# A change to a kernel

A Trainium2 kernel in raw Bass. Each change is traced through the code before it is run; then its result is given, and at the end why.

## The inputs

From the reference program:

~~~python
kernel_name = 'mk_xattn_ffn_d1_seqx_r2_58cb96'
~~~

The reference program's inputs, by name, type and shape:

~~~text
x: float32 [2, 2048, 512]
ctx_768: float32 [2, 77, 384]
L0_xattn_Wq: float32 [512, 512]
L0_xattn_bq: float32 [512]
L0_xattn_Wk: float32 [384, 512]
L0_xattn_bk: float32 [512]
L0_xattn_Wv: float32 [384, 512]
L0_xattn_bv: float32 [512]
L0_xattn_Wo: float32 [512, 512]
L0_xattn_bo: float32 [512]
L0_ffn_U1: float32 [512, 128]
L0_ffn_V1: float32 [128, 2048]
L0_ffn_b1: float32 [2048]
L0_ffn_U2: float32 [2048, 128]
L0_ffn_V2: float32 [128, 512]
L0_ffn_b2: float32 [512]
~~~

## The kernel

This version passes the check below. Parts that the changes do not touch are left out, as marked.

~~~python
import concourse.bass as bass
from concourse import mybir
from contextlib import ExitStack
F32 = mybir.dt.float32
F32R = mybir.dt.float32r
ALU = mybir.AluOpType
ACT = mybir.ActivationFunctionType
AX = mybir.AxisListType
P = 128
B, S, D = 2, 2048, 512
KV, CKV = 77, 384
H = 16
DH = D // H
GH = P // DH
G = H // GH
GW = GH * KV
HKV = H * KV
NCH = -(-HKV // P)
KD = D // P
KC = CKV // P
R, FF = 128, 2048
NFF = FF // P
EPS = 1e-5
CLAMP = 10000.0
SCALE = DH ** -0.5
PIECES = [(h, c) for h in range(H) for c in range(NCH) if c * P < (h + 1) * KV and (c + 1) * P > h * KV]
def head_at(q):
    return (q % G) * GH + q // G
NP = len(PIECES)
TA = 256
NA = B * S // TA
TPB = S // P
TB = 512
UB = TB // P
NB = B * S // TB
def num(j, b, d=0):
    return 2 * j + (b + d)
def there(total, j, b, d):
    return not isinstance(j, int) or 0 <= 2 * j + b + d < total
def shift(j, b, d):
    return j + (b + d) // 2, (b + d) % 2
def is_block(n, j, b):
    return isinstance(j, int) and 2 * j + b == n
def until(eng, sem, value):
    if not isinstance(value, int) or value > 0:
        eng.wait_ge(sem, value)
def pairs(total, body):
    for j in range(total // 2 + 1):
        body(j)
def xattn_ffn(nc, x, ctx, wq, bq, wk, bk, wv, bv, wo, bo, u1, v1, b1, u2, v2, b2, out):
    x_t = x.rearrange("b (t p) d -> (b t) p d", p=P)
    y_dram = nc.dram_tensor("y_between", [B * S, D], F32).ap()
# ... lines 53 to 56 left out
    with stack:
        def sb(name, shape, dt=F32):
            return stack.enter_context(nc.sbuf_tensor(name, shape, dt))
        def sem(name):
            return stack.enter_context(nc.semaphore(name))
# ... lines 62 to 72 left out
        q2t = sb("q2t_r", [P, 2, TB], F32R)
        ot = sb("ot_r", [P, 2, G, TA], F32R)
        u2_r = sb("u2_r", [P, 2, NFF, R], F32R)
        hs = sb("hs_r", [P, 4, 2, TB], F32R)
        z2t = wqo_r[:, 0:2 * KD * TB].rearrange("p (h k t) -> p h k t", h=2, k=KD)
        u1_r = zt_t[:, 0:2 * KD * R].rearrange("p (h k n) -> p h k n", h=2, k=KD)
        v2_r = zt_t[:, 2 * KD * R:2 * KD * R + 2 * D].rearrange("p (h n) -> p h n", h=2)
# ... lines 80 to 122 left out
        bank = [stack.enter_context(nc.psum_tensor(f"bank{i}", [P, 512], F32)) for i in range(4, 8)]
        ps_s = stack.enter_context(nc.psum_tensor("ps_s", [P, 4, 512], F32))
        B4, B5, B6, B7 = bank
        z_bank = lambda j, b, u: B6 if u == 0 else B7 if is_block(2, j, b) or is_block(3, j, b) else B4
        z2_bank = lambda j, b, t: (B4[:, :], ps_s[:, 0, :])[t % 2] if is_block(0, j, b) else B6[:, :]
        o2_bank = lambda j, b, t: (B7[:, :], B6[:, :], ps_s[:, 0, :], ps_s[:, 1, :])[t if is_block(NB - 1, j, b) else 0]
# ... lines 129 to 131 left out
        y_out = [sem(f"y_out{i}") for i in range(4)]
# ... lines 133 to 135 left out
        in_ffn, v_placed = sem("in_ffn"), sem("v_placed")
# ... lines 137 to 150 left out
        ffn_hi = [sem(f"ffn_hi_{n}") for n in ("u1", "v1", "v2", "u2")]
        ffn_lo = [sem(f"ffn_lo_{n}") for n in ("u1", "v1", "v2", "u2")]
        in_y = [sem(f"in_y{i}") for i in range(2)]
        outs = [sem(f"outs{i}") for i in range(2)]
# ... lines 155 to 157 left out
            sem(n) for n in ("z2t_full", "z2t_hi", "z2t_lo", "p1_full", "p1_hi", "p1_lo"))
        h_lo_last = sem("h_lo_last")
        h_full, h_gelu, h_hi, h_hi_odd, h_lo, h_lo_odd, u2_done, q2_hi, q2_lo, o2_full, o2_done = (
            sem(n) for n in ("h_full", "h_gelu", "h_hi", "h_hi_odd", "h_lo", "h_lo_odd", "u2_done", "q2_hi", "q2_lo",
                             "o2_full", "o2_done"))
        PASSES = ((0, 0), (0, 1), (1, 0))
        def tile_row(j, b, u):
            return 2 * j + (b * TPB + u)
        def piece_rows(h, c):
            first, end = max(h * KV, c * P), min((h + 1) * KV, (c + 1) * P)
            return first - c * P, first - h * KV, end - first
        block = stack.enter_context(nc.Block())
        wq_half = lambda w, half: w[:, :, half * D // 2:(half + 1) * D // 2]
        TURNS, DOWNS = (4, 6, 8, 10), (5, 7, 9, 11)
        ADDS, STATS, NORMS = (1, 5, 9, 13), (5, 7, 9, 10), (12, 13, 14, 15)
        EARLY = 4
        def final(j, b, c):
            return is_block(NB - 1, j, b) and c == NFF - 1
        def early(j, b, c):
            return is_block(0, j, b) and c < EARLY
        @block.sync
        def _(sp):
            def held(value):
                return value if isinstance(value, int) else sp.snap(value)
            def load_x(j, b):
                jj, bb = j, b
                for u in range(2):
                    k = 2 * bb + u
                    row = held(tile_row(jj, bb, u))
                    until(sp, z_done, 2 * (2 * jj + bb - 2) + u + 1)
                    sp.dma_start(xa[:, k, :], x_t[row, :, :]).then_inc(in_x[k], 16)
            sp.dma_start(ctx_f, ctx.rearrange("b k c -> k b c")).then_inc(in_ctx, 16)
# ... lines 190 to 200 left out
            sp.wait_ge(zeroed, 1)
            for q, (h, c) in enumerate(PIECES):
                p0, kv0, n = piece_rows(h, c)
                sp.dma_start(vrows[p0:p0 + n, :, q, :],
                             v_f[kv0:kv0 + n, :, head_at(h) * DH:(head_at(h) + 1) * DH]).then_inc(v_placed, 16)
                if q == NP // 2:
                    load_x(2, 0)
            def load_ffn():
                sp.wait_ge(k_full, 1)
                sp.dma_start(v1_f, v1).then_inc(in_ffn, 16)
                sp.dma_start(u2_f, u2.rearrange("(k p) n -> p k n", p=P)).then_inc(in_ffn, 16)
                sp.dma_start(u1_f, u1.rearrange("(k p) n -> p k n", p=P)).then_inc(in_ffn, 16)
                sp.dma_start(v2_f, v2).then_inc(in_ffn, 16)
            def load_y(j, b):
                until(sp, outs[b], 16 * UB * (j - 1))
                if is_block(2, j, b):
                    sp.wait_ge(ffn_lo[3], 1)
                sp.dma_start(y_of(j, b), y_b[j + b * (S // TB), :, :, :]).then_inc(in_y[b], 16)
            def body(j):
                for b in range(2):
                    if is_block(0, j, b):
                        sp.wait_ge(wo_lo, 1)
                    if is_block(3, j, b):
                        load_ffn()
                    if there(NA, j, b, 3) and not (is_block(0, j, b) or is_block(1, j, b)):
                        load_x(*shift(j, b, 3))
                    if is_block(NA - 2, j, b):
                        for k in range(2):
                            sp.wait_ge(y_out[k], 16 * (TB // TA))
                        sp.wait_ge(z_done, 2 * NA)
                        load_y(0, 0)
                    if is_block(NA, j, b):
                        for k in range(2, 4):
                            sp.wait_ge(y_out[k], 16 * (TB // TA))
                        sp.wait_ge(ffn_lo[1], 1)
                        load_y(0, 1)
                    if there(NA, j, b, -2):
                        for u in range(2):
                            k = 2 * b + u
                            row = held(tile_row(j - 1, b, u))
                            sp.wait_ge(y_done, 2 * num(j, b, -2) + u + 1)
                            sp.dma_start(y_t[row, :, :], xb[:, k, :]).then_inc(y_out[k], 16)
                    if there(NA, j, b, 0):
                        for u in range(2):
                            k = 2 * b + u
                            row = held(tile_row(j, b, u))
                            until(sp, y_out[k], 16 * j)
                            sp.dma_start(xb[:, k, :], x_t[row, :, :]).then_inc(in_xb[k], 16)
            pairs(NA, body)
            for k in range(4):
                sp.wait_ge(y_out[k], 16 * (NA // 2))
            def body2(j):
                for b in range(2):
                    if there(NB, j, b, 2):
                        load_y(j + 1, b)
                    if there(NB, j, b, -1):
                        jj, bb = shift(j, b, -1)
                        for t in range(UB):
                            row = UB * jj + (bb * TPB + t)
                            sp.wait_ge(o2_done, UB * num(j, b, -1) + t + 1)
                            sp.dma_start(out_t[row, :, :], y_of(jj, bb)[:, t, :])\
                              .then_inc(outs[bb], 16)
            for j in range(NB // 2 + 1):
                body2(j)
            for b in range(2):
                sp.wait_ge(outs[b], 16 * UB * (NB // 2))
        @block.gpsimd
        def _(pool):
            pool.memset(ident[:, :], 0.0).then_inc(const_ready, 1)
# ... lines 270 to 274 left out
            def rstd_of(j, b):
                n = 2 * j + b
                pool.wait_ge(mv_done, 2 * n + 2)
                until(pool, z_done, 2 * n - 2)
                pool.tensor_tensor(var_e[:, 2 * b:2 * b + 2], mv[:, 2 * b:2 * b + 2, 1], eps_c[:, 0:2],
                                   ALU.add).then_inc(var_done, 1)
                pool.wait_ge(var_done, n + 1)
                pool.tensor_tensor(rstd[:, 2 * b:2 * b + 2], var_e[:, 2 * b:2 * b + 2], mhalf[:, 0:2],
                                   ALU.pow).then_inc(rstd_done, 1)
# ... lines 284 to 286 left out
            pool.tensor_tensor(wq_half(wq_r[:, 1, :, :], 1), wq_half(wq_f, 1),
                               wq_half(wq_r[:, 0, :, :], 1).bitcast(F32), ALU.subtract).then_inc(wq_lo_pool, 1)
            rstd_of(0, 1)
            pool.wait_ge(wo_hi, 1)
            pool.tensor_tensor(wo_r[:, 1, :, :], wo_f, wo_r[:, 0, :, :].bitcast(F32),
                               ALU.subtract).then_inc(wo_lo, 1)
            def heads(t, k):
                return t[:, k, 0:HKV].rearrange("p (h w) -> p h w", h=H)
            def subtract_max(j, b, u):
                k = 2 * b + u
                pool.wait_ge(s_max, 2 * num(j, b) + u + 1)
                pool.tensor_tensor(heads(sc, k), heads(sc, k),
                                   smax[:, k, :].unsqueeze(2).broadcast_to([P, H, KV]),
                                   ALU.subtract).then_inc(s_sub, 1)
            def normalise(j, b, u):
                k = 2 * b + u
                pool.wait_ge(s_rec, 2 * num(j, b) + u + 1)
                pool.tensor_tensor(heads(sc, k), heads(sc, k),
                                   rsum[:, k, :].unsqueeze(2).broadcast_to([P, H, KV]),
                                   ALU.mult).then_inc(s_norm, 1)
            def x_plus_bo(j, b, u):
                k = 2 * b + u
                if is_block(0, j, b) and u == 0:
                    pool.wait_ge(in_bo, 16)
                pool.wait_ge(in_xb[k], 16 * (j + 1))
                pool.tensor_tensor(xb[:, k, :], xb[:, k, :], bias_row[:, :], ALU.add).then_inc(xb_done, 1)
            def rstd2_of(j, b):
                n = 2 * j + b
                pool.wait_ge(mv2, UB * (n + 1))
                until(pool, z2_done, UB * n)
                pool.tensor_tensor(var_b[:, :, 0], mv_b[:, :, 1], eps_c[:, :], ALU.add).then_inc(var2, 1)
                pool.wait_ge(var2, n + 1)
                pool.tensor_tensor(rstd_b[:, :, 0], var_b[:, :, 0], mhalf[:, :], ALU.pow).then_inc(rstd2, 1)
            def body(j):
                for b in range(2):
                    if there(NA, j, b, -1):
                        normalise(*shift(j, b, -1), 1)
                    if is_block(1, j, b):
                        rstd_of(1, 1)
                    if there(NA, j, b, 0):
                        subtract_max(j, b, 0)
                    if is_block(NA - 1, j, b):
                        rstd2_of(0, 0)
                    if there(NA, j, b, -1):
                        x_plus_bo(*shift(j, b, -1), 0)
                        x_plus_bo(*shift(j, b, -1), 1)
                    if is_block(0, j, b):
                        rstd_of(1, 0)
                        normalise(0, 0, 0)
                    if there(NA, j, b, 0):
                        subtract_max(j, b, 1)
                        if not is_block(0, j, b):
                            normalise(j, b, 0)
                    if there(NA, j, b, 3) and not is_block(0, j, b):
                        rstd_of(*shift(j, b, 3))
            pairs(NA, body)
            def y_plus_b2(j, b, t):
                if is_block(0, j, b) and t == 0:
                    pool.wait_ge(in_b2, 16)
                pool.wait_ge(z2_done, UB * (2 * j + b) + t + 1)
                y = y_of(j, b)[:, t, :]
                pool.tensor_tensor(y, y, bias_row[:, :], ALU.add).then_inc(yb_done, 1)
            rstd2_of(0, 1)
            def body2(j):
                for b in range(2):
                    for c in range(NFF):
                        if c % 2 and there(NB, j, b, 0) and not final(j, b, c):
                            pool.wait_ge(h_hi_odd, 8 * num(j, b) + c // 2 + 1)
                            pool.tensor_tensor(hs[:, c % 4, 1, :], hg[:, c % 4, :],
                                               hs[:, c % 4, 0, :].bitcast(F32), ALU.subtract)\
                                .then_inc(h_lo_odd, 1)
                        if c == 11 and there(NB, j, b, 2):
                            rstd2_of(j + 1, b)
                        if c in ADDS and there(NB, j, b, 0):
                            y_plus_b2(j, b, ADDS.index(c))
            for j in range(NB // 2 + 1):
                body2(j)
        @block.scalar
        def _(act):
            for row, v in ((0, bq), (G, bk), (2 * G, b1)):
                n = v.shape[0] // P
                act.dma_start(bias_f[row:row + n, :], v.rearrange("(g p) -> g p", p=P)).then_inc(in_bias, 16)
            act.dma_start(bias_row[:, :], bv.partition_broadcast(P)).then_inc(in_bv, 16)
            def turned_z(j, b):
                n = 2 * j + b
                for u in range(2):
                    bk_ = z_bank(j, b, u)
                    act.wait_ge(zt_full, 2 * n + u + 1)
                    act.activation(zt[:, 0, :, u * P:(u + 1) * P],
                                   bk_[:, :].rearrange("p (k t) -> p k t", k=KD), ACT.Copy).then_inc(zt_hi, 1)
            def q_copy(j, b, half):
                n = 2 * j + b
                act.wait_ge(q_full, 2 * n + half + 1)
                for i in range(2):
                    g = 2 * half + i
                    last = act.activation(qt[:, b, g, :], B4[:, i * TA:(i + 1) * TA], ACT.Identity,
                                          bias=bq_c[:, g:g + 1])
                last.then_inc(q_done, 1)
            for half in range(2):
                act.wait_ge(in_wq[half], 16)
                act.activation(wq_half(wq_r[:, 0, :, :], half), wq_half(wq_f, half), ACT.Copy).then_inc(wq_hi, 1)
                if half == 0:
                    turned_z(0, 0)
            act.wait_ge(bias_ready, 1)
            q_copy(0, 0, 0)
            act.wait_ge(in_wo, 16)
            act.activation(wo_r[:, 0, :, :], wo_f, ACT.Copy).then_inc(wo_hi, 1)
            q_copy(0, 0, 1)
            turned_z(0, 1)
            def copy_probs(j, b, u, parts):
                s = 2 * (2 * j + b) + u
                for part in parts:
                    c0, bk_ = 4 * part, (B5, B6, B5)[part]
                    nch = min(4, NCH - c0)
                    act.wait_ge(pt_full, 3 * s + (part + 1))
                    act.activation(pt[:, c0:c0 + nch, u * P:(u + 1) * P],
                                   bk_[:, 0:nch * P].rearrange("p (c t) -> p c t", c=nch),
                                   ACT.Copy).then_inc(pt_copied, 1)
            def exponent(j, b, u):
                k = 2 * b + u
                act.wait_ge(s_sub, 2 * num(j, b) + u + 1)
                act.activation(sc[:, k, 0:HKV], sc[:, k, 0:HKV], ACT.Exp).then_inc(s_exp, 1)
            def heads_high(j, b):
                n = 2 * j + b
                for half, bk_ in ((0, B5), (1, B6)):
                    act.wait_ge(pv_full, 2 * n + half + 1)
                    act.activation(ot[:, 0, 2 * half:2 * half + 2, :],
                                   bk_[:, :].rearrange("p (g t) -> p g t", g=2), ACT.Copy).then_inc(ot_hi, 1)
            def ffn_high(i):
                hi, src = ((u1_r[:, 0, :, :], u1_f), (v1_r[:, 0, :], v1_f), (v2_r[:, 0, :], v2_f),
                           (u2_r[:, 0, :, :], u2_f))[i]
                act.activation(hi, src, ACT.Copy).then_inc(ffn_hi[i], 1)
            def turned_z2(j, b, t):
                act.wait_ge(z2t_full, UB * (2 * j + b) + t + 1)
                act.activation(z2t[:, 0, :, t * P:(t + 1) * P],
                               z2_bank(j, b, t).rearrange("p (k t) -> p k t", k=KD),
                               ACT.Copy).then_inc(z2t_hi, 1)
            def p1_high(j, b):
                act.wait_ge(p1_full, 2 * j + b + 1)
                act.activation(p1t[:, b, 0, :], p1_bank(j, b)[:, :], ACT.Copy).then_inc(p1_hi, 1)
            def body(j):
                for b in range(2):
                    before, after = there(NA, j, b, -1), there(NA, j, b, 1)
                    for u in range(2):
                        if before:
                            copy_probs(*shift(j, b, -1), u, (0, 1))
                        if is_block(NA, j, b) and u == 0:
                            ffn_high(1)
                            p1_high(0, 0)
                        if after:
                            q_copy(*shift(j, b, 1), u)
                        if before:
                            copy_probs(*shift(j, b, -1), u, (2,))
                        if u == 0 and is_block(0, j, b):
                            act.wait_ge(v_copied, 2)
                            act.dma_start(bias_row[:, :], bo.partition_broadcast(P)).then_inc(in_bo, 16)
                        if u == 0 and there(NA, j, b, 0):
                            exponent(j, b, 0)
                    if there(NA, j, b, 2):
                        turned_z(j + 1, b)
                    if is_block(NA - 2, j, b):
                        act.wait_ge(q_full, 2 * NA)
                        act.wait_ge(in_ffn, 4 * 16)
                        ffn_high(0)
                        ffn_high(2)
                        ffn_high(3)
                    if is_block(NA - 1, j, b):
                        turned_z2(0, 0, 0)
                        turned_z2(0, 0, 1)
                    if there(NA, j, b, 0):
                        exponent(j, b, 1)
                    if is_block(NA, j, b):
                        gelu(0, 0, 0)
                        gelu(0, 0, 1)
                        act.wait_ge(xb_done, 2 * NA)
                        act.dma_start(bias_row[:, :], b2.partition_broadcast(P)).then_inc(in_b2, 16)
                    if before:
                        heads_high(*shift(j, b, -1))
                    if is_block(NA, j, b):
                        gelu(0, 0, 2)
                        gelu(0, 0, 3)
                    if is_block(NA - 1, j, b):
                        turned_z2(0, 0, 2)
                        turned_z2(0, 0, 3)
            def gelu(j, b, c):
                n = NFF * num(j, b) + c
                act.wait_ge(h_full, n + 1)
                if not isinstance(j, int) or n >= 4:
                    if c % 2:
                        act.wait_ge(h_lo_odd, 8 * num(j, b) + (c + 1) // 2 - 2)
                    else:
                        act.wait_ge(h_lo, 8 * num(j, b) + c // 2 - 1)
                act.activation(hg[:, c % 4, :], ps_s[:, c % 4, :], ACT.Gelu_apprx_tanh,
                               bias=b1_c[:, c:c + 1]).then_inc(h_gelu, 1)
            pairs(NA, body)
            def q2_high(j, b):
                act.wait_ge(u2_done, NFF * (2 * j + b + 1))
                act.activation(q2t[:, 0, :], (B4, B5)[b][:, :], ACT.Copy).then_inc(q2_hi, 1)
            def body2(j):
                for b in range(2):
                    for c in range(NFF):
                        if there(NB, j, b, 0):
                            n = NFF * num(j, b) + c
                            if not early(j, b, c):
                                gelu(j, b, c)
                            if c % 2:
                                if not isinstance(j, int) or n >= 4:
                                    act.wait_ge(u2_done, n - 3)
                                act.wait_ge(h_gelu, n + 1)
                                act.activation(hs[:, c % 4, 0, :], hg[:, c % 4, :], ACT.Copy)\
                                   .then_inc(h_hi_odd, 1)
                        if c == 3 and there(NB, j, b, -1):
                            q2_high(*shift(j, b, -1))
                        if c in TURNS and there(NB, j, b, 1):
                            turned_z2(*shift(j, b, 1), TURNS.index(c))
                        if c == 13 and there(NB, j, b, 1):
                            p1_high(*shift(j, b, 1))
            for j in range(NB // 2 + 1):
                body2(j)
        @block.vector
        def _(dve):
            def norm_stats(j, b, u):
                k = 2 * b + u
                n = 2 * (2 * j + b) + u
                dve.wait_ge(in_x[k], 16 * (j + 1))
                until(dve, z_done, n - 3)
                dve.bn_stats(stats[:, k, :], xa[:, k, :]).then_inc(stats_done, 1)
                dve.wait_ge(stats_done, n + 1)
                dve.memset(stall[:, :], 0.0)
                dve.bn_aggr(mv[:, k, :], stats[:, k, :]).then_inc(mv_done, 1)
            def norm_z(j, b):
                n = 2 * j + b
                dve.wait_ge(rstd_done, n + 1)
                for u in range(2):
                    k = 2 * b + u
                    until(dve, zt_full, 2 * n + u - 1)
                    dve.tensor_scalar(z[:, u, :], xa[:, k, :], mv[:, k, 0:1], rstd[:, k:k + 1],
                                      ALU.subtract, ALU.mult).then_inc(z_done, 1)
            def turned_z(j, b):
                n = 2 * j + b
                for u in range(2):
                    bk_ = z_bank(j, b, u)
                    dve.wait_ge(zt_hi, 2 * n + u + 1)
                    dve.tensor_tensor(zt[:, 1, :, u * P:(u + 1) * P],
                                      bk_[:, :].rearrange("p (k t) -> p k t", k=KD),
                                      zt[:, 0, :, u * P:(u + 1) * P].bitcast(F32),
                                      ALU.subtract).then_inc(zt_lo, 1)
            def v_sum(b):
                dve.wait_ge(v_full, b + 1)
                dve.tensor_tensor(v_f[:, b, :], (B5, B7)[b][0:KV, :], bias_row[0:KV, :],
                                  ALU.add).then_inc(v_copied, 1)
            dve.wait_ge(ctx_turned, 1)
            dve.tensor_copy(once[:, 0:KC * B * KV], B7[:, 0:KC * B * KV]).then_inc(ctx_copied, 1)
            dve.wait_ge(bias_turned, 1)
            dve.tensor_copy(bias_c[:, :], B5[:, 0:2 * G + NFF]).then_inc(bias_ready, 1)
            norm_stats(0, 0, 0)
            norm_stats(0, 0, 1)
            norm_z(0, 0)
            dve.wait_ge(wq_hi, 1)
            dve.tensor_tensor(wq_half(wq_r[:, 1, :, :], 0), wq_half(wq_f, 0),
                              wq_half(wq_r[:, 0, :, :], 0).bitcast(F32), ALU.subtract).then_inc(wq_lo, 1)
            turned_z(0, 0)
            dve.wait_ge(k_full, 1)
# ... lines 550 to 565 left out
            def clip(j, b, u):
                k, s = 2 * b + u, 2 * (2 * j + b) + u
                dve.wait_ge(s_full, s + 1)
                until(dve, pt_full, 3 * (s - 3))
                dve.tensor_scalar(sc[:, k, 0:HKV].rearrange("p (g w) -> p g w", g=G), ps_s[:, :, 0:GW],
                                  CLAMP, -CLAMP, ALU.min, ALU.max).then_inc(s_clip, 1)
            def heads(k):
                return sc[:, k, 0:HKV].rearrange("p (h w) -> p h w", h=H)
            def maxima(j, b, u):
                k, s = 2 * b + u, 2 * (2 * j + b) + u
                dve.wait_ge(s_clip, s + 1)
                dve.tensor_reduce(smax[:, k, :], heads(k), AX.X, ALU.max).then_inc(s_max, 1)
            def sums(j, b, u):
                k, s = 2 * b + u, 2 * (2 * j + b) + u
                dve.wait_ge(s_exp, s + 1)
                dve.tensor_reduce(ssum[:, k, :], heads(k), AX.X, ALU.add).then_inc(s_sum, 1)
                dve.wait_ge(s_sum, s + 1)
                dve.reciprocal(rsum[:, k, :], ssum[:, k, :]).then_inc(s_rec, 1)
            def heads_low(j, b):
                n = 2 * j + b
                for half, bk_ in ((0, B5), (1, B6)):
                    dve.wait_ge(ot_hi, 2 * n + half + 1)
                    dve.tensor_tensor(ot[:, 1, 2 * half:2 * half + 2, :],
                                      bk_[:, :].rearrange("p (g t) -> p g t", g=2),
                                      ot[:, 0, 2 * half:2 * half + 2, :].bitcast(F32),
                                      ALU.subtract).then_inc(ot_lo, 1)
            def y_sum(j, b, u):
                k, s = 2 * b + u, 2 * (2 * j + b) + u
                dve.wait_ge(o_full, s + 1)
                dve.wait_ge(xb_done, s + 1)
                dve.tensor_tensor(xb[:, k, :], B7[:, :], xb[:, k, :], ALU.add).then_inc(y_done, 1)
            def ffn_low(i):
                dve.wait_ge(ffn_hi[i], 1)
                lo, src, hi = ((u1_r[:, 1, :, :], u1_f, u1_r[:, 0, :, :]), (v1_r[:, 1, :], v1_f, v1_r[:, 0, :]),
                               (v2_r[:, 1, :], v2_f, v2_r[:, 0, :]), (u2_r[:, 1, :, :], u2_f, u2_r[:, 0, :, :]))[i]
                dve.tensor_tensor(lo, src, hi.bitcast(F32), ALU.subtract).then_inc(ffn_lo[i], 1)
            def norm_stats2(j, b, t):
                n = UB * (2 * j + b) + t
                dve.wait_ge(in_y[b], 16 * (j + 1))
                dve.bn_stats(stats_b[:, t, :], y_of(j, b)[:, t, :]).then_inc(stats2, 1)
                dve.wait_ge(stats2, n + 1)
                dve.memset(stall[:, :], 0.0)
                dve.bn_aggr(mv_b[:, t, :], stats_b[:, t, :]).then_inc(mv2, 1)
            def norm_z2(j, b, t):
                n = 2 * j + b
                dve.wait_ge(rstd2, n + 1)
                until(dve, z2t_full, UB * (n - 1) + t + 1)
                dve.tensor_scalar(z2[:, t, :], y_of(j, b)[:, t, :], mv_b[:, t, 0:1], rstd_b[:, t, :],
                                  ALU.subtract, ALU.mult).then_inc(z2_done, 1)
            def turned_z2(j, b, t):
                dve.wait_ge(z2t_hi, UB * (2 * j + b) + t + 1)
                dve.tensor_tensor(z2t[:, 1, :, t * P:(t + 1) * P],
                                  z2_bank(j, b, t).rearrange("p (k t) -> p k t", k=KD),
                                  z2t[:, 0, :, t * P:(t + 1) * P].bitcast(F32),
                                  ALU.subtract).then_inc(z2t_lo, 1)
            def p1_low(j, b):
                dve.wait_ge(p1_hi, 2 * j + b + 1)
                dve.tensor_tensor(p1t[:, b, 1, :], p1_bank(j, b)[:, :], p1t[:, b, 0, :].bitcast(F32),
                                  ALU.subtract).then_inc(p1_lo, 1)
            def h_split(j, b, c):
                n = NFF * num(j, b) + c
                dve.wait_ge(h_gelu, n + 1)
                if not isinstance(j, int) or n >= 4:
                    dve.wait_ge(u2_done, n - 3)
                dve.tensor_copy(hs[:, c % 4, 0, :], hg[:, c % 4, :]).then_inc(h_hi, 1)
                dve.wait_ge(h_hi, 8 * num(j, b) + c // 2 + 1)
                dve.tensor_tensor(hs[:, c % 4, 1, :], hg[:, c % 4, :],
                                  hs[:, c % 4, 0, :].bitcast(F32), ALU.subtract).then_inc(h_lo, 1)
            def first_blocks():
                clip(0, 0, 0)
# ... lines 636 to 657 left out
            def body(j):
                if isinstance(j, int) and j == 0:
                    first_blocks()
                    return
                for b in range(2):
                    here, before = there(NA, j, b, 0), there(NA, j, b, -1)
                    for u in range(2):
                        if here:
                            clip(j, b, u)
                            maxima(j, b, u)
                        if u == 0 and is_block(NA - 1, j, b):
                            norm_stats2(0, 0, 2)
                            norm_stats2(0, 0, 3)
                            ffn_low(0)
                        if u == 1 and is_block(NA - 1, j, b):
                            for t in range(UB):
                                norm_z2(0, 0, t)
                        if u == 1 and here:
                            sums(j, b, 0)
                        if u == 0 and there(NA, j, b, 2):
                            norm_z(j + 1, b)
                        if is_block(NA, j, b) and u == 0:
                            ffn_low(1)
                            p1_low(0, 0)
                            ffn_low(2)
                        if there(NA, j, b, -2):
                            y_sum(j - 1, b, u)
                        if is_block(NA, j, b) and u == 0:
                            ffn_low(3)
                        if is_block(NA + 1, j, b) and u == 0:
                            h_split(0, 0, 2)
                        if is_block(NA - 2, j, b):
                            norm_stats2(0, 0, u)
                        if there(NA, j, b, 3):
                            norm_stats(*shift(j, b, 3), u)
                    if there(NA, j, b, 2):
                        turned_z(j + 1, b)
                    if is_block(NA - 1, j, b):
                        turned_z2(0, 0, 0)
                        turned_z2(0, 0, 1)
                    if here and not is_block(NA - 1, j, b):
                        sums(j, b, 1)
                    if is_block(NA, j, b):
                        norm_stats2(0, 1, 0)
                        norm_stats2(0, 1, 1)
                    if before:
                        heads_low(*shift(j, b, -1))
                    if is_block(NA - 1, j, b):
                        turned_z2(0, 0, 2)
                        turned_z2(0, 0, 3)
                        sums(j, b, 1)
                    if is_block(NA, j, b):
                        norm_stats2(0, 1, 2)
                        norm_stats2(0, 1, 3)
                        h_split(0, 0, 0)
            pairs(NA, body)
            def q2_low(j, b):
                dve.wait_ge(q2_hi, 2 * j + b + 1)
                dve.tensor_tensor(q2t[:, 1, :], (B4, B5)[b][:, :], q2t[:, 0, :].bitcast(F32),
                                  ALU.subtract).then_inc(q2_lo, 1)
            def out_sum(j, b, t):
                n = UB * (2 * j + b) + t
                dve.wait_ge(o2_full, n + 1)
                dve.wait_ge(yb_done, n + 1)
                y = y_of(j, b)[:, t, :]
                dve.tensor_tensor(y, o2_bank(j, b, t), y, ALU.add).then_inc(o2_done, 1)
            for t in range(UB):
                norm_z2(0, 1, t)
            def body2(j):
                for b in range(2):
                    for c in range(NFF):
                        if there(NB, j, b, 0):
                            if c % 2 == 0 and not early(j, b, c):
                                h_split(j, b, c)
                        if there(NB, j, b, 0) and final(j, b, c):
                            dve.wait_ge(h_hi_odd, 8 * NB)
                            dve.tensor_tensor(hs[:, c % 4, 1, :], hg[:, c % 4, :],
                                              hs[:, c % 4, 0, :].bitcast(F32), ALU.subtract)\
                               .then_inc(h_lo_last, 1)
                        if c == 3 and there(NB, j, b, -1):
                            q2_low(*shift(j, b, -1))
                        if c in TURNS and there(NB, j, b, 1):
                            turned_z2(*shift(j, b, 1), TURNS.index(c))
                        if c in DOWNS and there(NB, j, b, -1):
                            out_sum(*shift(j, b, -1), DOWNS.index(c))
                        if c in STATS and there(NB, j, b, 2):
                            norm_stats2(j + 1, b, STATS.index(c))
                        if c in NORMS and there(NB, j, b, 2):
                            norm_z2(j + 1, b, NORMS.index(c))
                        if c == 13 and there(NB, j, b, 1):
                            p1_low(*shift(j, b, 1))
            for j in range(NB // 2 + 1):
                body2(j)
        @block.tensor
        def _(pe):
            def product(ps, lhs, rhs, first=True, last=True):
                for i, (a, c) in enumerate(PASSES):
                    mm = pe.matmul(ps, lhs(a), rhs(c), start=first and i == 0,
                                   stop=last and i == len(PASSES) - 1)
                return mm
# ... lines 758 to 791 left out
            def scores(j, b, u):
                n = 2 * j + b
                pe.wait_ge(q_done, 2 * n + 2)
                until(pe, s_clip, 2 * n + u)
                for g in range(G):
                    for i in range(GH):
                        rows = slice(i * DH, (i + 1) * DH)
                        last = pe.matmul(ps_s[:, i, g * KV:(g + 1) * KV], qt[rows, b, g, u * P:(u + 1) * P],
                                         kt[rows, g, b, :])
                last.then_inc(s_full, 1)
# ... lines 802 to 825 left out
            def value_steps(g):
                mine = [[(q, c) for q, (hh, c) in enumerate(PIECES) if hh == i * G + g] for i in range(GH)]
                for k in range(max(len(m) for m in mine)):
                    for head, m in enumerate(mine):
                        if k < len(m):
                            yield head, *m[k], k == 0, k == len(m) - 1
            def weigh_values(j, b):
                n = 2 * j + b
                pe.wait_ge(pt_copied, 6 * n + 6)
                for half, bk_ in ((0, B5), (1, B6)):
                    if half and (not isinstance(j, int) or n + 3 < NA):
                        pe.wait_ge(zt_lo, 2 * (n + 3) + 1)
                    for i in range(2):
                        for head, q, c, first, final in value_steps(2 * half + i):
                            d0 = head * DH
                            last = pe.matmul(bk_[d0:d0 + DH, i * TA:(i + 1) * TA], vrows[:, b, q, :],
                                             pt[:, c, :], start=first, stop=final)
                    last.then_inc(pv_full, 1)
            def project_out(j, b, u):
                n = 2 * j + b
                pe.wait_ge(ot_lo, 2 * n + 2)
                until(pe, y_done, 2 * n + u)
                for k in range(KD):
                    last = product(B7[:, :], lambda a: ot[:, a, k, u * P:(u + 1) * P],
                                   lambda a: wo_r[:, a, k, :], k == 0, k == KD - 1)
                last.then_inc(o_full, 1)
            def turn_z2(j, b, t):
                n = 2 * j + b
                pe.wait_ge(z2_done, UB * n + t + 1)
                if is_block(0, j, b):
                    until(pe, z2t_lo, t - 1)
                elif t == 0:
                    until(pe, p1_lo, n)
                else:
                    pe.wait_ge(z2t_lo, UB * n + t)
                for k in range(KD):
                    last = pe.transpose(z2_bank(j, b, t)[:, k * P:(k + 1) * P], z2[:, t, k * P:(k + 1) * P],
                                        ident[:, :])
                last.then_inc(z2t_full, 1)
            def project_u1(j, b):
                n = 2 * j + b
                pe.wait_ge(z2t_lo, UB * (n + 1))
                for k in range(KD):
                    last = product(p1_bank(j, b)[:, :], lambda a: u1_r[:, a, k, :], lambda a: z2t[:, a, k, :],
                                   k == 0, k == KD - 1)
                last.then_inc(p1_full, 1)
            def v_product(b):
                for k in range(KC):
                    last = pe.matmul((B5, B7)[b][0:KV, :], ctxt_f[:, k, b, :], wv_f[:, k, :],
                                     start=k == 0, stop=k == KC - 1)
                last.then_inc(v_full, 1)
            def keep_warm(n):
                for i in range(n):
                    pe.transpose(B6[:, 0:P], ident[:, :], ident[:, :])
# ... lines 880 to 887 left out
            pe.wait_ge(in_bias, 3 * 16)
            pe.transpose(B5[:, 0:2 * G + NFF], bias_f[:, :], ident[0:2 * G + NFF, 0:2 * G + NFF])\
              .then_inc(bias_turned, 1)
            keep_warm(16)
# ... lines 892 to 906 left out
            pe.wait_ge(wq_lo_pool, 1)
            project_q(0, 0, 1)
            turn_z(0, 1)
            pe.wait_ge(k_copied, 1)
            def hidden(j, b, c):
                n = 2 * j + b
                if c == 0:
                    pe.wait_ge(p1_lo, n + 1)
                if not isinstance(j, int) or NFF * n + c >= 4:
                    pe.wait_ge(h_gelu, NFF * n + c - 3)
                product(ps_s[:, c % 4, :], lambda a: v1_r[:, a, c * P:(c + 1) * P],
                        lambda a: p1t[:, b, a, :]).then_inc(h_full, 1)
            def project_u2(j, b, c):
                n = 2 * j + b
                if final(j, b, c):
                    pe.wait_ge(h_lo_last, 1)
                elif c % 2:
                    pe.wait_ge(h_lo_odd, 8 * n + (c + 1) // 2)
                else:
                    pe.wait_ge(h_lo, 8 * n + c // 2 + 1)
                if c == 0:
                    until(pe, q2_lo, n - 1)
                product((B4, B5)[b][:, :], lambda a: u2_r[:, a, c, :], lambda a: hs[:, c % 4, a, :],
                        c == 0, c == NFF - 1).then_inc(u2_done, 1)
            def body(j):
                for b in range(2):
                    here, before, after = there(NA, j, b, 0), there(NA, j, b, -1), there(NA, j, b, 1)
                    for u in range(2):
                        if here:
                            scores(j, b, u)
                        if before:
                            if isinstance(j, int) and num(j, b, -1) == 0 and u == 0:
                                pe.wait_ge(pad_zero, 1)
                            turn_probs(*shift(j, b, -1), u, (0, 1))
                        if is_block(NA, j, b) and u == 0:
                            pe.wait_ge(ffn_lo[0], 1)
                            project_u1(0, 0)
                        if is_block(NA, j, b) and u == 1:
                            hidden(0, 0, 1)
                        if after:
                            project_q(*shift(j, b, 1), u)
                        if before:
                            turn_probs(*shift(j, b, -1), u, (2,))
                        if there(NA, j, b, -2):
                            if isinstance(j, int) and num(j, b, -2) == 0 and u == 0:
                                pe.wait_ge(wo_lo, 1)
                                pe.wait_ge(zt_lo, 8)
                            project_out(j - 1, b, u)
                        if is_block(NA, j, b) and u == 0:
                            pe.wait_ge(ffn_lo[1], 1)
                            hidden(0, 0, 0)
                        if is_block(NA + 1, j, b) and u == 0:
                            pe.wait_ge(ffn_lo[3], 1)
                            project_u2(0, 0, 0)
                    if there(NA, j, b, 2):
                        turn_z(j + 1, b)
                    if is_block(NA - 1, j, b):
                        pe.wait_ge(s_clip, 2 * NA)
                        turn_z2(0, 0, 0)
                        turn_z2(0, 0, 1)
                    if before:
                        if is_block(1, j, b):
                            pe.wait_ge(v_placed, 16 * NP)
                        weigh_values(*shift(j, b, -1))
                    if is_block(NA - 1, j, b):
                        turn_z2(0, 0, 2)
                        turn_z2(0, 0, 3)
                    if is_block(NA, j, b):
                        hidden(0, 0, 2)
                        hidden(0, 0, 3)
            pairs(NA, body)
            def project_v2(j, b, t):
                n = 2 * j + b
                pe.wait_ge(q2_lo, n + 1)
                if is_block(0, j, b) and t == 0:
                    pe.wait_ge(ffn_lo[2], 1)
                    pe.wait_ge(y_done, 2 * NA)
                if not is_block(NB - 1, j, b) or t == 0:
                    until(pe, o2_done, UB * n + t)
                product(o2_bank(j, b, t), lambda a: q2t[:, a, t * P:(t + 1) * P],
                        lambda a: v2_r[:, a, :]).then_inc(o2_full, 1)
            def body2(j):
                for b in range(2):
                    for c in range(NFF):
                        if there(NB, j, b, 0) and not early(j, b, c):
                            hidden(j, b, c)
                        if c >= 3 and there(NB, j, b, 0) and not (is_block(0, j, b) and c == 3):
                            project_u2(j, b, c - 3)
                        if c < 3 and there(NB, j, b, -1):
                            project_u2(*shift(j, b, -1), NFF + c - 3)
                        if c in TURNS and there(NB, j, b, 1):
                            turn_z2(*shift(j, b, 1), TURNS.index(c))
                        if c in DOWNS and there(NB, j, b, -1):
                            project_v2(*shift(j, b, -1), DOWNS.index(c))
                        if c == 12 and there(NB, j, b, 1):
                            project_u1(*shift(j, b, 1))
            for j in range(NB // 2 + 1):
                body2(j)
_NAMES = ["x", "ctx_768", "L0_xattn_Wq", "L0_xattn_bq", "L0_xattn_Wk", "L0_xattn_bk", "L0_xattn_Wv",
          "L0_xattn_bv", "L0_xattn_Wo", "L0_xattn_bo", "L0_ffn_U1", "L0_ffn_V1", "L0_ffn_b1",
          "L0_ffn_U2", "L0_ffn_V2", "L0_ffn_b2"]
def kernel(**inputs):
    import numpy as np
    import concourse.bacc as bacc
    from concourse.bass_utils import run_bass_kernel_spmd
    nc = bacc.Bacc("TRN2", target_bir_lowering=False, num_devices=1)
    arrays, args = {}, []
    for name in _NAMES:
        a = np.ascontiguousarray(inputs[name])
        arrays[f"in_{name}"] = a
        args.append(nc.dram_tensor(f"in_{name}", a.shape, mybir.dt.from_np(a.dtype), kind="ExternalInput").ap())
    out = nc.dram_tensor("out", inputs["x"].shape, F32, kind="ExternalOutput").ap()
    xattn_ffn(nc, *args, out)
    r = run_bass_kernel_spmd(nc, [arrays], core_ids=[0])
    return r.results[0]["out"]
~~~

## The check

Each version is built for the chip and then run in the instruction-level simulator with its race detector on. The run must end, and the outputs must be finite and agree with the reference within bounds. A version can fail by a data race, a semaphore race, a deadlock, NaN or inf, wrong values, a read of memory that it has not written, or a refusal by the build. The simulator fills memory that was never written with NaN and refuses most reads of bytes that still belong to an earlier tile.

## Change 1, to the kernel above

~~~diff
--- before.py
+++ after.py
@@ -170,7 +170,10 @@
         wq_half = lambda w, half: w[:, :, half * D // 2:(half + 1) * D // 2]
         TURNS, DOWNS = (4, 6, 8, 10), (5, 7, 9, 11)
         ADDS, STATS, NORMS = (1, 5, 9, 13), (5, 7, 9, 10), (12, 13, 14, 15)
+        LAST_ADDS = (1, 3, 5, 9)
         EARLY = 4
+        def q2_parts(j, b):
+            return [slice(0, TA), slice(TA, TB)] if is_block(NB - 1, j, b) else [slice(0, TB)]
         def final(j, b, c):
             return is_block(NB - 1, j, b) and c == NFF - 1
         def early(j, b, c):
@@ -213,8 +216,6 @@
                 sp.dma_start(v2_f, v2).then_inc(in_ffn, 16)
             def load_y(j, b):
                 until(sp, outs[b], 16 * UB * (j - 1))
-                if is_block(2, j, b):
-                    sp.wait_ge(ffn_lo[3], 1)
                 sp.dma_start(y_of(j, b), y_b[j + b * (S // TB), :, :, :]).then_inc(in_y[b], 16)
             def body(j):
                 for b in range(2):
@@ -229,11 +230,16 @@
                             sp.wait_ge(y_out[k], 16 * (TB // TA))
                         sp.wait_ge(z_done, 2 * NA)
                         load_y(0, 0)
-                    if is_block(NA, j, b):
+                    if is_block(NA - 1, j, b):
                         for k in range(2, 4):
                             sp.wait_ge(y_out[k], 16 * (TB // TA))
                         sp.wait_ge(ffn_lo[1], 1)
                         load_y(0, 1)
+                    if is_block(NA, j, b):
+                        for k in range(2):
+                            sp.wait_ge(y_out[k], 2 * 16 * (TB // TA))
+                        sp.wait_ge(ffn_lo[3], 1)
+                        load_y(1, 0)
                     if there(NA, j, b, -2):
                         for u in range(2):
                             k = 2 * b + u
@@ -251,7 +257,7 @@
                 sp.wait_ge(y_out[k], 16 * (NA // 2))
             def body2(j):
                 for b in range(2):
-                    if there(NB, j, b, 2):
+                    if there(NB, j, b, 2) and not is_block(0, j, b):
                         load_y(j + 1, b)
                     if there(NB, j, b, -1):
                         jj, bb = shift(j, b, -1)
@@ -357,8 +363,9 @@
                                 .then_inc(h_lo_odd, 1)
                         if c == 11 and there(NB, j, b, 2):
                             rstd2_of(j + 1, b)
-                        if c in ADDS and there(NB, j, b, 0):
-                            y_plus_b2(j, b, ADDS.index(c))
+                        adds = LAST_ADDS if is_block(NB - 1, j, b) else ADDS
+                        if c in adds and there(NB, j, b, 0):
+                            y_plus_b2(j, b, adds.index(c))
             for j in range(NB // 2 + 1):
                 body2(j)
         @block.scalar
@@ -431,7 +438,6 @@
                         if before:
                             copy_probs(*shift(j, b, -1), u, (0, 1))
                         if is_block(NA, j, b) and u == 0:
-                            ffn_high(1)
                             p1_high(0, 0)
                         if after:
                             q_copy(*shift(j, b, 1), u)
@@ -444,12 +450,14 @@
                             exponent(j, b, 0)
                     if there(NA, j, b, 2):
                         turned_z(j + 1, b)
+                    if is_block(NA - 4, j, b):
+                        act.wait_ge(in_ffn, 4 * 16)
+                        ffn_high(3)
+                        ffn_high(1)
                     if is_block(NA - 2, j, b):
                         act.wait_ge(q_full, 2 * NA)
-                        act.wait_ge(in_ffn, 4 * 16)
                         ffn_high(0)
                         ffn_high(2)
-                        ffn_high(3)
                     if is_block(NA - 1, j, b):
                         turned_z2(0, 0, 0)
                         turned_z2(0, 0, 1)
@@ -481,7 +489,8 @@
             pairs(NA, body)
             def q2_high(j, b):
                 act.wait_ge(u2_done, NFF * (2 * j + b + 1))
-                act.activation(q2t[:, 0, :], (B4, B5)[b][:, :], ACT.Copy).then_inc(q2_hi, 1)
+                for cols in q2_parts(j, b):
+                    act.activation(q2t[:, 0, cols], (B4, B5)[b][:, cols], ACT.Copy).then_inc(q2_hi, 1)
             def body2(j):
                 for b in range(2):
                     for c in range(NFF):
@@ -677,15 +686,16 @@
                         if u == 0 and there(NA, j, b, 2):
                             norm_z(j + 1, b)
                         if is_block(NA, j, b) and u == 0:
-                            ffn_low(1)
                             p1_low(0, 0)
                             ffn_low(2)
                         if there(NA, j, b, -2):
                             y_sum(j - 1, b, u)
-                        if is_block(NA, j, b) and u == 0:
-                            ffn_low(3)
                         if is_block(NA + 1, j, b) and u == 0:
                             h_split(0, 0, 2)
+                        if is_block(NA - 3, j, b) and u == 0:
+                            ffn_low(3)
+                        if is_block(NA - 2, j, b) and u == 0:
+                            ffn_low(1)
                         if is_block(NA - 2, j, b):
                             norm_stats2(0, 0, u)
                         if there(NA, j, b, 3):
@@ -712,9 +722,10 @@
                         h_split(0, 0, 0)
             pairs(NA, body)
             def q2_low(j, b):
-                dve.wait_ge(q2_hi, 2 * j + b + 1)
-                dve.tensor_tensor(q2t[:, 1, :], (B4, B5)[b][:, :], q2t[:, 0, :].bitcast(F32),
-                                  ALU.subtract).then_inc(q2_lo, 1)
+                for i, cols in enumerate(q2_parts(j, b)):
+                    dve.wait_ge(q2_hi, 2 * j + b + i + 1)
+                    dve.tensor_tensor(q2t[:, 1, cols], (B4, B5)[b][:, cols], q2t[:, 0, cols].bitcast(F32),
+                                      ALU.subtract).then_inc(q2_lo, 1)
             def out_sum(j, b, t):
                 n = UB * (2 * j + b) + t
                 dve.wait_ge(o2_full, n + 1)
@@ -919,8 +930,14 @@
             def project_u2(j, b, c):
                 n = 2 * j + b
                 if final(j, b, c):
+                    pe.wait_ge(h_hi_odd, 8 * NB)
+                    for a in range(2):
+                        pe.matmul((B4, B5)[b][:, :], u2_r[:, a, c, :], hs[:, c % 4, 0, :], start=False, stop=False)
                     pe.wait_ge(h_lo_last, 1)
-                elif c % 2:
+                    pe.matmul((B4, B5)[b][:, :], u2_r[:, 0, c, :], hs[:, c % 4, 1, :], start=False, stop=True)\
+                      .then_inc(u2_done, 1)
+                    return
+                if c % 2:
                     pe.wait_ge(h_lo_odd, 8 * n + (c + 1) // 2)
                 else:
                     pe.wait_ge(h_lo, 8 * n + c // 2 + 1)
@@ -977,7 +994,7 @@
             pairs(NA, body)
             def project_v2(j, b, t):
                 n = 2 * j + b
-                pe.wait_ge(q2_lo, n + 1)
+                pe.wait_ge(q2_lo, n + 1 + (1 if is_block(NB - 1, j, b) and t >= 2 else 0))
                 if is_block(0, j, b) and t == 0:
                     pe.wait_ge(ffn_lo[2], 1)
                     pe.wait_ge(y_done, 2 * NA)
~~~

### Trace

1. Hunks in order.
- Adds `LAST_ADDS` and `q2_parts`: two column halves for block 7 (`NB - 1`), one full slice otherwise.
- `load_y` loses its `ffn_lo[3]` wait.
- Sync `body`: `load_y(0, 1)` moves from block 16 to 15. `load_y(1, 0)` moves from `body2` block 0 to block 16, with `y_out[0..1]` and `ffn_lo[3]` waits. `body2` skips block 0.
- Pool: the last block's bias adds run at c = 1, 3, 5, 9.
- Scalar: `ffn_high(3)` and `ffn_high(1)` move to block 12 with the `in_ffn` wait. `q2_high` works by parts.
- Vector: `ffn_low(3)` moves to block 13 and `ffn_low(1)` to block 14. `q2_low` works by parts.
- Tensor: the final `project_u2` is unrolled. `project_v2` waits one higher for t >= 2 of block 7.

2. Constants: NA = 16, NB = 8, UB = 4, NFF = 16, TB//TA = 2. Row tiles are `2 * j + (b * TPB + u)`, so b is the batch. `load_y(1, 0)` reads batch 0, tiles 4 to 7, stored by blocks j = 2 and 3 with b = 0. That is four stores on each of `y_out[0]` and `y_out[1]`, value 64, and `2 * 16 * (TB // TA)` = 64. `load_y(0, 1)` needs two stores on `y_out[2..3]`, value 32.

3. Can another store in flight help to fill those counts? Sync runs `until(sp, y_out[k], 16 * j)` before each refill of `xb`. At block 14 (j = 7) it waits for 112 on `y_out[0..1]`, which is all seven stores issued on them so far. At block 13 (j = 6) it waits for 96 on `y_out[2..3]`, all six. No store on those counters is outstanding at either moved load, so no mixture is possible.

4. `in_y[0]` now gets its second increment from block 16, while `norm_stats2(0, 0, t)` waits for 16. The Trainium skill's DMA page warns that two DMAs in flight on one semaphore can meet a wait early. Is the first load finished by then? At block 15 sync waits `y_done` >= 27 and 28 to store block 13. Those come from `y_sum` in vector block 15. Before them the vector stream passed `norm_stats2(0, 0, 0)` and `(0, 0, 1)` in block 14, and `(0, 0, 2)` and `(0, 0, 3)` in block 15 ahead of its first `y_sum`. All 16-waits were met, so the two loads never overlap.

5. `in_y[1]`: the load of (0, 1) is issued at block 15, that of (1, 1) in `body2` block 1. Between them stand the final `y_out` waits, which require `y_sum(15)` at vector block 17, after the `norm_stats2(0, 1, t)` of block 16. `load_y(2, 0)` waits for `outs[0]` >= 64, thus after `out_sum` of block 0 and after `norm_stats2(1, 0, t)`. These are ordered as well.

6. Buffers: `y_of` and `v1_r` are defined in lines left out. Each moved load keeps its old release: `ffn_lo[1]` for (0, 1) and `ffn_lo[3]` for (1, 0). Whether (1, 0) also relied on the final `y_out` waits for its bytes is not visible. Whether `v1_r` shares bytes with something alive in block 12 is not visible either; `u2_r` is its own `sb` tensor, so `ffn_high(3)` is safe early. `ffn_high(0)` and `ffn_high(2)`, which write `zt_t`, stay behind `q_full` = 32.

7. Deadlock? Vector block 13 waits `ffn_hi[3]` from scalar block 12, after `turned_z(14)`. That needs `zt_full` from tensor block 12 and `norm_z(14)` in vector block 12, all earlier. `ffn_low(1)` in block 14 needs `ffn_hi[1]`, also from scalar block 12. Sync block 15 waits `ffn_lo[1]`; up to there the vector stream needs x rows issued by sync at block 14 or before. The `in_ffn` total of 64 comes from the loads at block 3. No cycle shows.

8. The final `project_u2` (block 7, c = 15): `PASSES` is (0,0), (0,1), (1,0). The two matmuls with `hs[:, c % 4, 0, :]` use `u2_r` halves 0 and 1; the third uses half 0 with the low part. The products are (0,0), (1,0), (0,1): the same set. `start=False` fits, since c = 0 opened the group. `h_hi_odd` >= 64 is eight odd chunks in each of eight blocks, the last being this chunk. `h_lo_last` guards the low part, and `return` skips the old path. One increment of `u2_done` remains, giving 128.

9. `LAST_ADDS` indices run 0, 1, 2, 3 at c = 1, 3, 5, 9. Each `y_plus_b2` waits `z2_done` >= 28 + t + 1, met during block 5, so the earlier place is safe and `yb_done` keeps its order.

10. Counts of the split: blocks 0 to 6 give `q2_hi` = 7. Block 7 gives 8 and 9. The vector waits are `2 * j + b + i + 1` = 8 and 9; `q2_lo` likewise ends at 9. `project_v2` waits 8 for t = 0, 1 (columns 0 to 255) and 9 for t = 2, 3. The bytes of `q2t` are covered, and the writes of the second half are disjoint from the reads by t = 0, 1.

11. Which PSUM bank do the halves use? Block 7 has b = 1, so `(B4, B5)[b]` is B5 for both. Scalar issues `act.activation(q2t[:, 0, cols], (B4, B5)[b][:, cols], ...)` for columns 0:256, then at once for 256:512, with no wait between. The first completion raises `q2_hi` to 8. Vector then runs `dve.tensor_tensor(q2t[:, 1, cols], (B4, B5)[b][:, cols], ...)` on B5 columns 0:256. Nothing holds back the scalar read of B5 columns 256:512. Both reads cover all 128 partitions, so all four quadrants.

12. Does it matter that both only read, in disjoint columns? The Trainium skill's PSUM page says two engines on one bank and quadrant at once raise `PSUM_COLLISION`, ScalarE read against VectorE read included, whether columns match or not, and that the readers mostly get wrong data. Before the change the single `q2_hi` increment came after the whole scalar read, so the vector read followed it. Other printed pairs keep this: `heads_high` and `heads_low` use B5 then B6, and `turned_z2` finishes a bank on scalar before vector reads it. This pair is the only new sharing. The second scalar read and the first vector read start at nearly the same moment, so they overlap on an ordinary schedule.

13. Does `project_v2` collide as well? For block 7 its outputs go to B7, B6, `ps_s` 0 and 1, none of them B5. The first two wait behind `o2_done` >= 28 and earlier `z2t_lo` releases. That part stays clean.

14. Weighing: values, counts and DMA orders close. The certain new fact is two unordered engines reading B5 together in block 7, a PSUM bank conflict. What remains open is whether the checker counts a pair of reads, and the unseen placement of `v1_r` and `y_of`. The forecast is a failure as a race through the bank conflict, with substantial doubt, since no byte is written and read without order.

Verdict before the run: it fails with a data race (chance of passing: 46 in 100).

### Result

The version failed with a data race.

~~~text
PsumBankConflict: PSUM bank conflict (core 0): DVE READ(bank5) and the earlier Activation READ(bank5) both use PSUM bank 1, partitions 0-31, and nothing orders them: the earlier instruction is Activation instruction #510 and engine DVE is only synchronized with Activation instructions through #509.
Prior Instruction I-2050 : ACT Activation out=[dt.float32r@q2t_r_set+256:[[1024, 128], [1, 256]]] in=[dt.float32@bank5_set+256:[[512, 128], [1, 256]], 0, 1, 0] func=ActivationFunctionType.Copy  update:S[q2_hi]++1
Current Instruction I-3607 : DVE TensorTensor wait:S[q2_hi]>=8 out=[dt.float32r@q2t_r_set+512:[[1024, 128], [1, 256]]] in=[dt.float32@bank5_set:[[512, 128], [1, 256]], dt.float32@q2t_r_set:[[1024, 128], [1, 256]]] op=AluOpType.subtract  update:S[q2_lo]++1
  Fi
~~~

## Trying a fix

Steps 11 and 12 found it: Activation #510 (I-2050, columns 256 to 511 of `bank5`) is unordered with DVE I-3607, whose `q2_hi` >= 8 reaches only #509. DVE must await both increments, 9, before either half; earlier blocks still await one.

~~~diff
--- before.py
+++ after.py
@@ -723,6 +723,6 @@
             pairs(NA, body)
             def q2_low(j, b):
-                for i, cols in enumerate(q2_parts(j, b)):
-                    dve.wait_ge(q2_hi, 2 * j + b + i + 1)
+                dve.wait_ge(q2_hi, 2 * j + b + len(q2_parts(j, b)))
+                for cols in q2_parts(j, b):
                     dve.tensor_tensor(q2t[:, 1, cols], (B4, B5)[b][:, cols], q2t[:, 0, cols].bitcast(F32),
                                       ALU.subtract).then_inc(q2_lo, 1)
~~~

Block 7 now waits for `q2_hi` >= 9, so both Activation reads of B5 end before DVE reads it; blocks 0 to 6 wait for 1 to 7 as before. Scalar issues both halves without waiting for DVE, so no cycle arises. `q2_lo` still reaches 8 and 9 for `project_v2`, whose outputs avoid B5. The message came in the last block, so a hidden earlier fault is unlikely, though a later race or a count at the tail remains possible. Chance of passing: 90 in 100.

The patched version passed the check.

The run confirms that ordering both scalar reads of B5 before the vector reads cures the conflict; the patched version was not run on a chip. The cause's "DVE must await both increments" is too strong: holding the second scalar read until the first `q2_lo` increment would also order the pair. Given up is the overlap of scalar's second half with vector's first, so the scalar split releases nothing sooner; `project_v2` keeps its split waits.

## Why change 1 failed

The rule comes from the Trainium skill's PSUM page and the check: no two engines may use one bank and quadrant together, read against read included. On a chip this would harm: that page measured a ScalarE read with a VectorE read raising `PSUM_COLLISION`, with readers mostly getting wrong data. Before the change, one increment of `q2_hi` after one whole-width `act.activation` protected B5.

The trace in hindsight. Steps 11 and 12 decided it, and they hold, as does the count of `q2_hi` in step 10: 7 before block 7, then 8 and 9. The result settles step 14's doubt whether the checker counts a pair of reads: it does. Step 6 rested on left-out lines, the definitions of `y_of` and `v1_r`; the patched version keeps the moved loads and passed, so the check found no fault there. The trace named no second fault.

To carry over. When one PSUM read is split into column parts with a semaphore increment after each, check that the engine released by the first part does not touch the same bank in the same 32-partition quadrants while the other engine still reads the second part; disjoint columns and read-only access give no protection.
